# A change to a kernel

A Trainium2 kernel in Tile. Each change is traced through the code before it is run; then its result is given, and at the end why.

## The kernel

This version passes the check below. Parts that the changes do not touch are left out, as marked.

~~~python
import itertools
from contextlib import ExitStack
import numpy as np
import concourse.bass as bass
import concourse.tile as tile
from concourse import mybir
from concourse.bass import ds, ts
from concourse.masks import make_identity
from concourse._compat import with_exitstack
FP = mybir.dt.float32
FR = mybir.dt.float32r
AF = mybir.ActivationFunctionType
ALU = mybir.AluOpType
PSUM = bass.MemoryType.PSUM
DRAM = bass.MemoryType.DRAM
P = 128
H = 32
HD = 32
# ... lines 19 to 50 left out
):
    nc = tc.nc
    B, S, D = x.shape
    INTER = wg_t.shape[1]
    KC = D // P
    NT = S // P
    NIC = (INTER + P - 1) // P
    NMOD = wmod.shape[1] // D
    HALF = D // 2
    const = ctx.enter_context(tc.tile_pool(name="const", bufs=1))
    dram = ctx.enter_context(tc.tile_pool(name="dram", bufs=1, space=DRAM))
# ... lines 62 to 80 left out
    for h in range(H):
        r0 = (h % 4) * HD
# ... lines 83 to 90 left out
    with tc.tile_pool(name="prep", bufs=1) as prep, tc.tile_pool(
        name="wmod", bufs=4
    ) as wmp, tc.tile_pool(name="prep_ps", bufs=6, space=PSUM) as pps, tc.tile_pool(
# ... lines 94 to 160 left out
    def normalize(dst, t, small, nm):
        st = small.tile([P, 2, 6], FP, tag="st", name=f"st_{nm}")
# ... lines 163 to 182 left out
    with tc.tile_pool(name="qkv", bufs=1) as qkvp:
        for b in range(B):
# ... lines 185 to 187 left out
            with tc.tile_pool(name="hT", bufs=1) as hp, tc.tile_pool(
                name="wq", bufs=12
            ) as wqp, tc.tile_pool(name="xin", bufs=2) as xp, tc.tile_pool(
                name="raw", bufs=2
            ) as rawp, tc.tile_pool(name="qsmall", bufs=4) as sm, tc.tile_pool(
                name="mm_ps", bufs=2, space=PSUM
            ) as mmp, tc.tile_pool(name="tp_ps", bufs=4, space=PSUM) as tpp:
# ... lines 195 to 243 left out
            with tc.tile_pool(name="wo", bufs=1) as wop, tc.tile_pool(
                name="att", bufs=3
            ) as ap_, tc.tile_pool(name="tok", bufs=2) as tkp, tc.tile_pool(
                name="asmall", bufs=4
            ) as sm, tc.tile_pool(name="sc_ps", bufs=2, space=PSUM) as scp, tc.tile_pool(
                name="pt_ps", bufs=2, space=PSUM
            ) as ptp, tc.tile_pool(name="av_ps", bufs=2, space=PSUM) as avp:
                wo = wop.tile([P, KC, D], FP, tag="wo", name=f"wo_{b}")
# ... lines 252 to 256 left out
                def scores(qt, h):
                    if h == 0:
                        ao = tkp.tile([P, D], FP, tag="ao", name=f"ao_{b}_{qt}")
                        sums = sm.tile([P, H], FP, tag="sums", name=f"sums_{b}_{qt}")
# ... lines 261 to 263 left out
                    W = (qt + 1) * P
                    r0, k = (h % 4) * HD, h // 4
# ... lines 266 to 317 left out
                def project(qt):
                    ao, _, xr, _ = rowt.pop(qt)
# ... lines 320 to 351 left out
    with tc.tile_pool(name="ffn", bufs=1) as fp, tc.tile_pool(name="fsmall", bufs=3) as sm:
        x2 = [fp.tile([P, D], FP, tag=f"x2_{t}", name=f"x2_{t}") for t in range(B * NT)]
        h2T = [fp.tile([P, KC, 512], FP, tag=f"h2T_{g}", name=f"h2T_{g}") for g in range(B * S // 512)]
        gb = [fp.tile([P, D], FP, tag=f"gb{b}", name=f"gb{b}") for b in range(B)]
        with tc.tile_pool(name="xn", bufs=2) as xp, tc.tile_pool(
            name="tp2_ps", bufs=4, space=PSUM
        ) as tpp, tc.tile_pool(name="gb_ps", bufs=1, space=PSUM) as gbp:
# ... lines 359 to 374 left out
        with tc.tile_pool(name="wgu", bufs=2) as wp, tc.tile_pool(
            name="wd", bufs=2
        ) as wdp, tc.tile_pool(name="act", bufs=3) as acp, tc.tile_pool(
            name="gu_ps", bufs=2, space=PSUM
        ) as gup, tc.tile_pool(name="dn_ps", bufs=4, space=PSUM) as dnp:
# ... lines 380 to 391 left out
            for i in range(NIC):
# ... lines 393 to 401 left out
                wd = wdp.tile([P, D], FP, tag="wd", name=f"wd_{i}")
# ... lines 403 to 408 left out
                for tb in range(B * S // 512):
                    gp = gup.tile([P, 512], FP, tag="gp", name=f"gp_{i}_{tb}")
                    up = gup.tile([P, 512], FP, tag="up", name=f"up_{i}_{tb}")
                    for ps, w in ((gp, wg), (up, wu)):
                        for k in range(KC):
                            nc.tensor.matmul(
                                ps[0:n, :], w[:, k, 0:n], h2T[tb][:, k, :],
# ... lines 416 to 426 left out
                    if pending is not None:
# ... lines 428 to 431 left out
def kernel_body(
# ... lines 433 to 440 left out
    wout_t: bass.AP,
    wg_t: bass.AP,
    wu_t: bass.AP,
    wd_t: bass.AP,
# ... lines 445 to 450 left out
):
    nc = tc.nc
    B, S, D = x.shape
    INTER = wg_t.shape[1]
    KC = D // P
    NT = S // P
    NIC = (INTER + P - 1) // P
    NMOD = wmod.shape[1] // D
    HALF = D // 2
    QB = 512
    flag = ctx.enter_context(tc.tile_pool(name="flag", bufs=1))
# ... lines 462 to 470 stand in the diff
    dram = ctx.enter_context(tc.tile_pool(name="dram", bufs=1, space=DRAM))
    x1_dram = [
        dram.tile([P, D], FP, tag=f"x1_{t}", name=f"x1_{t}") for t in range(B * NT)
    ]
    hop_dram = [
        [dram.tile([P, 7, KC // 2, P], FP, tag=f"hop_{b}_{j}", name=f"hop_{b}_{j}") for j in range(NT // 2)]
        for b in range(B)
# ... lines 478 to 483 left out
    ao_dram = [
        [dram.tile([P, KC, QB], FP, tag=f"ao_{b}_{qb}", name=f"ao_{b}_{qb}") for qb in range(S // QB)]
        for b in range(B)
    ]
    wt_dram = [
        dram.tile([P, 4, KC // 2, HALF], FP, tag=f"wt_{r}", name=f"wt_{r}") for r in range(4)
    ]
    sum_dram, rec_dram = (
        [
            [dram.tile([H, QB], FP, tag=f"{n}_{b}_{qb}", name=f"{n}_{b}_{qb}") for qb in range(S // QB)]
# ... lines 494 to 499 left out
    PAIRS = [(r, P) for r in range(0, INTER - 2 * P + 1, 2 * P)]
    if INTER % (2 * P):
        PAIRS.append((INTER // (2 * P) * 2 * P, INTER % (2 * P) // 2))
    NPR = len(PAIRS)
    WHOLE = 2 * (INTER // (2 * P))
    assert INTER % 2 == 0 and 2 * NPR == NIC and PAIRS[-1][1] > 64 and B == 2
    hop2_dram = [dram.tile([P, 7, KC // 2, NJ, P], FP, tag=f"hs_{b}", name=f"hs_{b}") for b in range(B)]
    wd_dram = [dram.tile([P, 2, D], FP, tag=f"wd_{p}", name=f"wd_{p}") for p in range(NPR)]
    act_dram = [dram.tile([P, NJ, 2, NIC, P], FP, tag=f"act_{b}", name=f"act_{b}") for b in range(B)]
# ... lines 509 to 516 left out
    kw = const.tile([P, NT, H], FP, name="kw")
    with tc.tile_pool(name="kwp", bufs=1) as kwp:
        for span, e, h0, h1 in ((128, 7, 0, 4), (256, 6, 4, 8), (QB, 4, 8, H)):
# ... lines 520 to 526 left out
    NR_ = H * QB // P
    most = const.tile([P, NR_], FP, name="most")
    nc.gpsimd.memset(most, 1.0)
    least_r = const.tile([P, NR_], FP, name="least_r")
# ... lines 531 to 538 left out
    MC = 32
# ... lines 540 to 550 left out
    def mod_vectors(g, ps, pool, psum_tile, adrow=None):
# ... lines 552 to 559 left out
        for m in (2 * g, 2 * g + 1):
            if m in (1, 4):
                nc.vector.tensor_scalar_add(modt[:, m], modt[:, m], 1.0)
            if m in gate_dram:
                r0 = (m - 2 * g) * 2 * MC
# ... lines 565 to 582 left out
    qpools = [
        early.enter_context(tc.tile_pool(name=n, bufs=k))
        for n, k in (("a", 2), ("w", 1), ("raw", 4), ("part", 1), ("qs", 1), ("xin", 2), ("qsmall", 2))
    ]
    with tc.tile_pool(name="prep", bufs=1) as prep, tc.tile_pool(
        name="wmod", bufs=2 * KC
    ) as wmp, tc.tile_pool(name="prep_ps", bufs=1, space=PSUM) as pps:
# ... lines 590 to 616 left out
    def normalize(tiles, outs, small, nm):
        n = len(tiles)
        mv = small.tile([P, n, 2], FP, tag="mv", name=f"mv_{nm}")
        for m, t in enumerate(tiles):
            st = small.tile([P, 2, 6], FP, tag=f"st{m}", name=f"st_{nm}_{m}")
# ... lines 622 to 624 left out
        def rest_():
            ve = small.tile([P, n], FP, tag="ve", name=f"ve_{nm}")
            nc.vector.tensor_scalar_add(ve, mv[:, :, 1], EPS)
            lv = small.tile([P, n], FP, tag="lv", name=f"lv_{nm}")
            ln = nc.scalar.activation(lv, mv[:, :, 1], AF.Ln, bias=eps_t)
            if last_exp[0] is not None:
                behind(ln, last_exp[0])
            rstd = small.tile([P, n], FP, tag="rstd", name=f"rstd_{nm}")
            nc.scalar.activation(rstd, lv, AF.Exp, scale=-0.5)
            fix = small.tile([P, n], FP, tag="fix", name=f"fix_{nm}")
            nc.vector.tensor_mul(fix, rstd, rstd)
            nc.vector.tensor_mul(fix, fix, ve)
            nc.vector.tensor_scalar(fix, fix, -0.5, 1.5, ALU.mult, ALU.add)
            nc.vector.tensor_mul(rstd, rstd, fix)
            for m, (t, o) in enumerate(zip(tiles, outs)):
# ... lines 640 to 651 left out
    class Banks:
        def __init__(self, two, others):
            self.two, self.others = two, others
            self.at = self.nt = self.made = 0
            self.seen = -1
        def pair(self):
            self.at ^= 1
            return self.two[self.at], self.two[1 - self.at]
        def fresh(self):
            return len(self.others) > 1 or self.made != self.seen
        def turn(self):
            self.seen = self.made
            self.nt = (self.nt + 1) % len(self.others)
            return self.others[self.nt]
    SEVEN = (
        ("x", "A11", "B11", "P1"), ("y", "A12", "B21", "P2"), ("x", "S2", "T2", "U2"),
        ("y", "S1", "T1", "P5"), ("x", "S3", "T3", "U3"), ("y", "S4", "B22", "P53"),
        ("x", "A22", "T4", "U6"),
    )
    QUAD = {"P2": (0, 0), "P53": (0, 1), "U6": (1, 0), "U3": (1, 1)}
    MATE = {"P2": "P1", "P53": "U2", "U3": "P5"}
    SLOT = {q: i for i, q in enumerate(("A11", "A12", "S3", "A22", "S1", "S2", "S4"))}
    def sums_a(a, e0, e1):
        v = {q: a[:, i] for q, i in SLOT.items()}
        e0.tensor_add(v["S1"], v["S3"], v["A22"])
        e0.tensor_sub(v["S2"], v["S1"], v["A11"])
        e1.tensor_sub(v["S3"], v["A11"], v["S3"])
# ... lines 679 to 689 stand in the diff
        }
        def load(q):
            if q in BLOCKS:
                kh, n = BLOCKS[q]
                nc.sync.dma_start(
                    bt[q], w[ds(kh * D // 2, D // 2), ds(n * HALF, HALF)].rearrange("(k p) f -> p k f", p=P)
                )
            elif made:
                nc.sync.dma_start(bt[q], sums[:, PARTS[q]])
        for q in order:
            load(q)
            if halfway is not None and q == order[0]:
                halfway()
        if not made:
            for k in range(KC // 2):
                nc.vector.tensor_sub(bt["T1"][:, k], bt["B12"][:, k], bt["B11"][:, k])
                nc.vector.tensor_sub(bt["T2"][:, k], bt["B22"][:, k], bt["T1"][:, k])
            for k in range(KC // 2):
                nc.gpsimd.tensor_sub(bt["T3"][:, k], bt["B22"][:, k], bt["B12"][:, k])
            for k in range(KC // 2):
                nc.gpsimd.tensor_sub(bt["T4"][:, k], bt["B21"][:, k], bt["T2"][:, k])
            for q in ("T1", "T2", "T3", "T4"):
                nc.sync.dma_start(sums[:, PARTS[q]], bt[q])
        return bt
    def seven(a, bt, banks, read, between, grain):
        x, y = banks.pair()
        for c_, qa, qb_, q in SEVEN:
            bank = x if c_ == "x" else y
            first = q in ("P1", "P2", "P5")
            for j in range(KC // 2):
                matmul(
                    bank, a(qa, j), bt[qb_][:, j, :],
                    start=(first and j == 0), stop=(j == KC // 2 - 1), skip_group_check=True,
# ... lines 723 to 727 left out
            read(q, bank)
# ... lines 729 to 731 left out
    def turned(tile_, t_bank, dst, mul, add, g, shared=True):
# ... lines 733 to 735 left out
        for j in range(4):
            k = 4 * g + j
            if j % 2 == 0 or not shared:
                nc.vector.tensor_scalar(dst(k), tp[:, j, :], mul(k), add(k), ALU.mult, ALU.add)
            else:
                last_act[0] = nc.scalar.activation(
                    dst(k), tp[:, j, :], AF.Identity, scale=mul(k), bias=add(k)
# ... lines 743 to 746 left out
    class Todo:
        def __init__(self, banks):
            self.banks, self.list, self.due = banks, [], None
        def first(self, go, now):
# ... lines 751 to 759 left out
        def add(self, go):
            self.list.append(go)
# ... lines 762 to 798 left out
    def projections(b, pools, banks, places, extra=None, other=None, side=lambda n, e: None):
        ap_, wp_, rawp, partp, qsp, xp, sm = pools
# ... lines 801 to 804 left out
        for part in range(3):
            bt = weights_b(wp_, wqkv_t[:, ts(part, D)], f"{b}_{part}", wt_dram[part], other, b == 0 and part == 1)
# ... lines 807 to 863 left out
    settled = set()
    def width(qb, jb):
        return (qb + 1) * QB - max(qb * QB, jb * P)
    def unit_us(b, qb, k, jb):
        n, span, end = width(qb, jb), SPAN.get(k, QB), (qb + 1) * QB
        y0 = end - n
        parts = [y + span - max(y, y0) for y in range(y0 // span * span, end, span)]
        return 0.5 * (0.4 + sum(1.2 + 4 * 0.39 * w / 512 for w in parts) - (0.25 + 0.8 * n / 512))
    GROUPS = [(b, qb, k) for b in range(B) for qb in range(S // QB) for k in range(KC)]
    UNITS = [(b, qb, k, jb) for b, qb, k in GROUPS for jb in range(4 * qb + 4)]
    def attention(pools, adders, banks):
        chp, prp, rsp, scp, avp = pools
# ... lines 876 to 890 left out
        def scores(b, qb, k, jb):
            qc, kc, _ = chunks[b, qb, k]
            y0 = max(qb * QB, jb * P)
# ... lines 894 to 897 left out
            first = None
            for half in (1, 0):
# ... lines 900 to 904 left out
                for g in range(2):
                    r0 = (2 * half + g) * HD
                    ins = matmul(
                        sp[:, g, 0:n], kc[r0 : r0 + HD, ts(jb, P)], qc[r0 : r0 + HD, ds(y0 - qb * QB, n)],
                        start=True, stop=True,
                    )
                    if first is None:
                        first = ins
                    else:
                        behind(ins, first)
                out_[half] = (sp, p)
            for half in range(2):
                sp, p = out_[half]
                for g in range(2):
                    h_ = 4 * k + 2 * half + g
                    for y in range(y0 // span * span, end, span):
                        lo, hi = max(y, y0) - y0, y + span - y0
# ... lines 922 to 925 left out
                if jb * P >= qb * QB:
# ... lines 927 to 931 left out
        def weigh(b, qb, k, jb, ps):
            y0 = max(qb * QB, jb * P)
            n = (qb + 1) * QB - y0
            off = y0 - qb * QB
            last = 4 * qb + 3
            if jb == 0:
                acc[0] = avp.tile([P, QB], FP, tag="av", name=f"av_{b}_{k}_{qb}")
                acc[1] = ps
            vs = chunks[b, qb, k][2][:, jb, :]
            for g in range(4):
                matmul(
                    acc[0][ts(g, HD), ds(off, n)], vs[:, ts(g, HD)], ps[g // 2][:, g % 2, 0:n],
                    start=(jb == 0), stop=(jb == last),
                )
            if jb == last:
                ao = rsp.tile([P, QB], FP, tag="ao", name=f"aot_{b}_{k}_{qb}")
                nc.scalar.copy(ao, acc[0])
                nc.sync.dma_start(ao_dram[b][qb][:, k, :], ao)
            if jb:
                for half in range(2):
                    dst = acc[1][half][:, :, ds(off, n)]
                    adders[b](half, jb).tensor_add(dst, dst, ps[half][:, :, 0:n])
        def settle(b, qb, k, ps):
            sm = banks.turn()
            for g in range(4):
# ... lines 957 to 978 stand in the diff
        for i, u in enumerate(UNITS + [None] * (LAG + 2)):
            if u is not None:
                queue.append((*u, scores(*u)))
                yield unit_us(*u)
            if due and (due[0][0] + 1 == i or due[0][0] == i and banks.fresh()):
                settle(*due.pop(0)[1:])
                yield 1.2
            if i >= LAG and queue:
                b, qb, k, jb, ps = queue.pop(0)
                weigh(b, qb, k, jb, ps)
                if jb == 4 * qb + 3:
                    due.append((i + 1, b, qb, k, acc[1]))
                    yield from chunk(GROUPS.index((b, qb, k)) + 2)
                yield unit_us(b, qb, k, jb)
    def together(att, dense, share):
        a = d = 0.0
        live = True
        for us in itertools.chain([0.0], att):
            more = us is None
            assert live or not more
            a += us or 0.0
            while live and (more or d < share(a)):
                us = next(dense, -1.0)
                if us is None:
# ... lines 1003 to 1005 left out
                d += us
                more = False
        for _ in dense:
            pass
    def alone(dense):
        for _ in dense:
# ... lines 1012 to 1018 stand in the diff
        nc.gpsimd.tensor_sub(t["T4"], b21, t["T2"])
        t.update(B11=b11, B21=b21, B22=b22)
        for i, q in enumerate(TOKEN_OPS):
            nc.sync.dma_start(hop2_dram[b][:, i, :, j], t[q])
    def out_weights(i, pool):
        w = pool.tile([P, 5, HALF], FP, tag="wos", name=f"wos_{i}")
        for kh in range(2):
            nc.sync.dma_start(w[:, 2 * kh : 2 * kh + 2], wout_t[ds((kh * 4 + i) * P, P), :].rearrange("p (n e) -> p n e", n=2))
        nc.gpsimd.tensor_sub(w[:, 0], w[:, 1], w[:, 0])
        nc.gpsimd.tensor_sub(w[:, 4], w[:, 3], w[:, 0])
        nc.gpsimd.tensor_sub(w[:, 1], w[:, 3], w[:, 1])
# ... lines 1030 to 1047 stand in the diff
        blocks = (
            (0, 0, "A11", nc.vector), (0, 1, "A12", nc.gpsimd), (1, 1, "A22", nc.vector), (1, 0, "A21", nc.gpsimd),
        )
        for m, kh, q, eng in blocks:
            nc.sync.dma_start(a[q], ao_dram[b][qb][:, ds(kh * 4, 4), ds(y0 + m * P, P)])
        yield
        for m, kh, q, eng in blocks:
            eng.tensor_mul(a[q], a[q], rb[:, ds(kh * 4, 4), ts(m, P)])
        nc.vector.tensor_add(a["S1"], a["A21"], a["A22"])
        nc.vector.tensor_sub(a["S2"], a["S1"], a["A11"])
        a["S3"] = a["A21"]
        nc.gpsimd.tensor_sub(a["S3"], a["A11"], a["A21"])
        nc.gpsimd.tensor_sub(a["S4"], a["A12"], a["S2"])
        made[b, j] = a
        yield
    def operands(b, j, *args):
        alone(operand(b, j, *args))
        return made[b, j]
    made = {}
    gates = {}
    def output(b, js, pools, banks, bt, todo, keep, q0=1, after=None):
        gap_, ap_, tkp, partp, hbp, sm = pools
        while (b, 2 * js[0] * P // QB) not in settled:
            yield None
        if b not in gates:
            gates[b] = gap_.tile([P, D], FP, tag="ga", name=f"ga_{b}")
            nc.sync.dma_start(gates[b], gate_dram[2][b].partition_broadcast(P))
        ga = gates[b]
        for j in js:
            while (b, 2 * j * P // QB) not in settled:
                yield None
            qts = (2 * j, 2 * j + 1)
            a = made.get((b, j)) or operands(b, j, ap_)
            xs = []
            for m in range(2):
                xr = tkp.tile([P, D], FP, tag="xr", name=f"xr_{b}_{qts[m]}")
# ... lines 1084 to 1088 left out
            def ahead(e):
                if e == 2 and nxt not in made and not step and (nxt[0], 2 * nxt[1] * P // QB) in settled:
                    step[0] = operand(*nxt, ap_)
                    next(step[0])
                elif e == 6 and step and nxt not in made:
                    next(step[0])
            def read(q, bank):
                if q in ("P1", "U2", "P5"):
                    part_t[q] = partp.tile([P, 512], FP, tag=q, name=f"o{q}_{b}_{j}")
                    nc.scalar.copy(part_t[q], bank)
                    return
                m, n = QUAD[q]
                yg = part_t[MATE.get(q, "P5")]
                if q == "U6":
                    nc.vector.tensor_mul(yg, ga[:, ts(n, HALF)], bank)
                else:
                    nc.vector.tensor_add(yg, yg, bank)
                    nc.gpsimd.tensor_mul(yg, yg, ga[:, ts(n, HALF)])
                nc.gpsimd.tensor_add(xs[m][:, ts(n, HALF)], xs[m][:, ts(n, HALF)], yg)
            yield from seven(lambda q, i: a[q][:, i, :], bt, banks, read, todo.places(q0, 1, ahead), 2)
            yield from todo.run(len(todo.list), True)
            if after is not None and j == NJ - 1:
# ... lines 1111 to 1114 left out
            todo.first(normalize(xs, xn, sm, f"f{b}_{j}"), b == 1 and j >= NJ // 2 - 1)
            h2 = keep(b, j)
            for m in range(2):
                for g in range(2):
                    def go(bank, m=m, g=g, xn=xn, h2=h2, j=j):
                        turned(
                            xn[m], bank, lambda k: h2[:, k, m, :],
                            lambda k: modt[:, 4, k, b : b + 1], lambda k: modt[:, 3, k, b : b + 1], g, q0 == 3,
                        )
                        if (m, g) == (1, 1):
# ... lines 1125 to 1131 stand in the diff
        return nc.gpsimd if half and jb % 2 else nc.vector
    def in_range():
        nc.vector.tensor_scalar(most, most, RS_MAX, None, ALU.is_le)
        nc.vector.tensor_scalar(least_r, least_r, RS_MIN, None, ALU.is_ge)
# ... lines 1136 to 1142 stand in the diff
        nc.vector.tensor_scalar(total, total, 0.0, None, ALU.is_equal)
        nc.vector.tensor_mul(total, total, fine)
        lows = psp("lows")[0:1, 0:P]
        transpose(lows, total, ident)
        least = pool.tile([1, 1], FP, name="least")
        nc.vector.tensor_reduce(least, lows, mybir.AxisListType.X, ALU.min)
        bad = pool.tile([1, 1], FP, name="bad")
# ... lines 1150 to 1152 left out
    bankp = late_pools.enter_context(tc.tile_pool(name="bank", bufs=1, space=PSUM, side="right"))
    three = [bankp.tile([P, 512], FP, tag=f"bank{i}", name=f"bank{i}") for i in range(3)]
    with ExitStack() as st:
        five = st.enter_context(tc.tile_pool(name="five", bufs=1, space=PSUM))
        wmr = st.enter_context(tc.tile_pool(name="wmr", bufs=6))
        mrw = st.enter_context(tc.tile_pool(name="mrw", bufs=1))
        wosp = st.enter_context(tc.tile_pool(name="wos", bufs=1))
        nxp = st.enter_context(tc.tile_pool(name="next", bufs=1))
        wxp = st.enter_context(tc.tile_pool(name="wx", bufs=1, side="right"))
# ... lines 1162 to 1165 left out
        sums = {g: more[g - 1] for g in range(1, NMOD // 2)}
        pieces = [(g, k, n0) for k in range(KC) for g in sums for n0 in (0, 2)]
# ... lines 1168 to 1170 left out
        def late(todo, n):
            for i in left[:n]:
                def go(bank, i=i):
# ... lines 1174 to 1176 left out
                    mod_product(sums[g], loaded.pop(0), k, n0)
                todo.add(go)
            del left[:n]
        def vectors(todo):
# ... lines 1181 to 1186 left out
            for r, v in ((R_AG, ag), (R_AU, au)):
                late_load(rows[r : r + WHOLE, :], v[0 : WHOLE * P].rearrange("(k p) -> k p", p=P))
                if WHOLE < NIC:
                    n = PAIRS[-1][1]
                    late_load(
                        rows[r + WHOLE : r + NIC, 0:n], v[WHOLE * P : INTER].rearrange("(k p) -> k p", p=n)
                    )
            def go(bank):
                transpose(bank[:, 0:P], rows, ident)
                nc.vector.tensor_copy(vt, bank[:, 0:NR])
                nc.vector.tensor_scalar_mul(vt[:, R_QW : R_QB + KC], vt[:, R_QW : R_QB + KC], SCALE)
            todo.add(go)
        def extra(todo, n):
# ... lines 1200 to 1212 left out
            if n == 9:
                assert not left
                for g, ps in sums.items():
                    todo.add(
                        lambda bank, g=g, ps=ps: mod_vectors(
                            g, ps, mrw, bank.rearrange("p (r c) -> p r c", r=4), adrow
# ... lines 1219 to 1227 left out
    apools = [
        att.enter_context(tc.tile_pool(name=n, bufs=k, side="right"))
        for n, k in (("chunk", 2), ("prob", 6), ("rs", 1))
    ] + [
        att.enter_context(tc.tile_pool(name=n, bufs=k, space=PSUM))
# ... lines 1233 to 1235 left out
    low = ctx.enter_context(ExitStack())
    ost = ctx.enter_context(ExitStack())
    right = {}
    def keep(b, j):
        return right["hb"].tile([P, KC, 2, P], FP, tag="h2", name=f"h2t_{b}_{j}")
    out_args = []
    def dense_work():
# ... lines 1243 to 1260 stand in the diff
    att_us = [
        sum(2 * unit_us(*u) for u in UNITS if u[0] == b) + 1.2 * len(GROUPS) / B for b in range(B)
    ]
    def share(a):
        if a < att_us[0]:
            return LEAD + DENSE0 * a / (0.98 * att_us[0])
        return LEAD + DENSE0 + DENSE1 * max(a - att_us[0] - 8.0, 0.0) / (att_us[1] - 8.0)
    together(attention(apools, (halves, mostly), banks), dense_work(), share)
    att.close()
    opools, _, bt, todo, _ = out_args
    in_range()
# ... lines 1272 to 1280 stand in the diff
        st = []
        for kh in range(2):
            t = stp.tile([P, 2, KC // 2, 2 * P], FP, tag="wst", name=f"wst_{p}_{kh}")
            for i, w_t in enumerate((wg_t, wu_t)):
                eng.dma_start(
                    t[:, i, :, 0 : 2 * n],
                    w_t[ds(kh * D // 2, D // 2), ds(r0, 2 * n)].rearrange("(k p) f -> p k f", p=P),
                )
            st.append(t)
        return st
    staged = [stage(0)]
    hs_tiles = {}
    def tokens_in(b, i, eng=nc.sync):
        t = hs_tiles[b, i]
        raw = right["raw"].tile([P, KC // 2, NJ * P], FP, tag="traw", name=f"traw_{b}_{i}")
        eng.dma_start(raw, hop2_dram[b][:, i].rearrange("p k j t -> p k (j t)"))
        nc.scalar.copy(t[:, 0], raw)
# ... lines 1298 to 1307 left out
    def first_tokens():
        ost.close()
        right["raw"] = gu.enter_context(tc.tile_pool(name="traw", bufs=2, side="right", reuse_waits="tile"))
        hsp = gu.enter_context(tc.tile_pool(name="hs", bufs=1, side="right", reuse_waits="tile"))
# ... lines 1312 to 1314 left out
    low.close()
    late_pools.close()
    last_read = [None]
    def hold(ins):
        if last_read[0] is not None:
            behind(ins, last_read[0])
        return ins
    def ternary(w, at, pool):
        junk = pool.tile([P, 2048], mybir.dt.bfloat16, tag="junk", name=f"junk_{at}")
        n = w.shape[0]
        shape = list(w.shape[1:])
        j = junk[0:n, 0 : int(np.prod(shape))]
        if len(shape) > 1:
            j = j.rearrange("p (a b) -> p a b", a=shape[0])
        hold(nc.vector.scalar_tensor_tensor(
            j, w, 0.0, w, ALU.is_gt, ALU.not_equal, accum_out=count_a[0:n, at : at + 1]
        ))
        hold(nc.vector.tensor_scalar(
            j, w, -1.0, None, ALU.is_equal, ALU.add, accum_out=count_b[0:n, at : at + 1]
        ))
    def exact(t, at, bank, pool):
        matmul(bank, ident_r, t, start=True, stop=True)
        junk = pool.tile([P, 2048], mybir.dt.bfloat16, tag="junk", name=f"probe_{at}")[:, 0:512]
        nc.vector.scalar_tensor_tensor(
            junk, bank, 1.0, t.bitcast(FP), ALU.mult, ALU.not_equal, accum_out=count_a[:, at : at + 1]
        )
    if True:
        turns = [0]
        ffp.append(ff.enter_context(tc.tile_pool(name="ff_b", bufs=1, space=PSUM)))
        def ffbank(nm):
            turns[0] += 1
            i = (turns[0] - 1) % 8
            return ffp[i // 4].tile([P, 512], FP, tag=f"ff{i}", name=nm)
        hsp = gu.enter_context(tc.tile_pool(name="hs6", bufs=1, side="right", reuse_waits="tile"))
        jkp = ff.enter_context(tc.tile_pool(name="junk", bufs=1))
        with gu:
            W_ORDER = ("A11", "A12", "S2", "S1", "S3", "S4", "A22")
            token_tiles([5, 6], hsp)
            def weight_operands(p, st, b):
                n = PAIRS[p][1]
                raw = {
                    q: st[kh].rearrange("p a k f -> p (a k) f")[:, :, ds(m * n, n)]
                    for q, m, kh in (("A11", 0, 0), ("A12", 0, 1), ("A21", 1, 0), ("A22", 1, 1))
                }
                W = {q: wsp.tile([P, 2, KC // 2, P], FR, tag=f"w{q}", name=f"w{q}_{b}_{p}") for q in W_ORDER}
                f = {q: v.rearrange("p a k f -> p (a k) f")[:, :, 0:n] for q, v in W.items()}
                g = {q: v.bitcast(FP) for q, v in f.items()}
                nc.scalar.copy(f["A11"], raw["A11"])
                nc.scalar.copy(f["A12"], raw["A12"])
                nc.gpsimd.tensor_add(f["S1"], raw["A21"], raw["A22"])
                nc.gpsimd.tensor_sub(f["S2"], g["S1"], raw["A11"])
                nc.gpsimd.tensor_sub(f["S3"], raw["A11"], raw["A21"])
                nc.gpsimd.tensor_sub(f["S4"], raw["A12"], g["S2"])
                nc.scalar.copy(f["A22"], raw["A22"])
                if b == (p == 0):
                    for kh in range(2):
# ... lines 1371 to 1376 stand in the diff
                if b:
                    for i in range(7):
                        tokens_in(b, i)
                for p in range(NPR):
                    n = PAIRS[p][1]
                    if p == 1:
                        pinned[0] = True
# ... lines 1384 to 1400 stand in the diff
                            ps = bank[mat, c_]
                            for k in range(KC // 2):
                                for hl in range(2):
                                    matmul(
                                        ps[0:n], W[qa][:, i, k, 0:n], tiles[e][:, hl, k, :],
                                        start=(q in ("P1", "P2", "P5") and k == 0 and hl == 0),
                                        stop=(k == KC // 2 - 1 and hl == 1), skip_group_check=True,
                                    )
                            if q in ("P1", "U2", "P5"):
                                part[mat, q] = ptp.tile([P, 512], FP, tag=f"{mat}{q}", name=f"{mat}{q}_{b}_{p}")
                                nc.scalar.copy(part[mat, q][0:n], ps[0:n])
# ... lines 1412 to 1429 stand in the diff
                            ins = nc.vector.scalar_tensor_tensor(
                                u[0:n], done["u"][0:n], vt[0:n, R_AU + ib : R_AU + ib + 1], g[0:n], ALU.mult, ALU.mult
                            )
                            if q == "U6":
                                last_read[0] = ins
                            nc.sync.dma_start(
                                act_dram[b][0:n, :, h, ib, :], u[0:n].rearrange("p (j t) -> p j t", j=NJ)
                            )
            for b in range(B):
                pinned[0] = b > 0
# ... lines 1440 to 1466 stand in the diff
                        lo = lop[h].tile([P, NIC, P], FR, tag="alo", name=f"lo_{b}_{t}")
                        for v in ((slice(0, P), slice(0, WHOLE)), (slice(0, n1), slice(WHOLE, NIC))):
                            nc.scalar.copy(hi[v[0], v[1]], a[v[0], v[1]])
                            nc.vector.tensor_sub(lo[v[0], v[1]], a[v[0], v[1]], hi[v[0], v[1]].bitcast(FP))
                        if (b, t) == (0, 0):
                            more_wd(range(NPR))
                            for b_ in range(B):
                                gb.append(gbp.tile([P, D], FP, name=f"gb{b_}"))
                                nc.scalar.dma_start(gb[b_], gate_dram[5][b_].partition_broadcast(P))
                        pss = [ffbank(f"dn_{b}_{t}_{n}") for n in range(2)]
                        for ib in range(NIC):
                            rows = PAIRS[ib // 2][1]
                            for s_, src_ in enumerate((hi, lo)):
                                for n in range(2):
                                    matmul(
                                        pss[n], src_[0:rows, ib, :], wd[ib // 2][0:rows, ib % 2, ts(n, HALF)],
                                        start=(ib == 0 and s_ == 0), stop=(ib == NIC - 1 and s_ == 1),
                                    )
                        x1 = xp1.tile([P, D], FP, tag="x1", name=f"x1_{b}_{t}")
                        nc.sync.dma_start(x1, x1_dram[b * NT + t])
                        y = yp.tile([P, D], FP, tag="y", name=f"y_{b}_{t}")
                        for n in range(2):
                            nc.vector.tensor_mul(y[:, ts(n, HALF)], pss[n], gb[b][:, ts(n, HALF)])
                            nc.gpsimd.tensor_add(y[:, ts(n, HALF)], y[:, ts(n, HALF)], x1[:, ts(n, HALF)])
                            nc.sync.dma_start(out[b, ts(t, P), ts(n, HALF)], y[:, ts(n, HALF)])
# ... lines 1492 to 1498 stand in the diff
    ff.close()
    work.close()
    wrong = nc.values_load(bad_i[0:1, 0:1], min_val=0, max_val=1)
    with tc.If(wrong > 0):
        general_block(
            tc, x, wqkv_t, q_ln_w, q_ln_b, k_ln_w, k_ln_b, wout_t, wg_t, wu_t, wd_t,
# ... lines 1505 to 1523 left out
def kernel(**inputs):
# ... lines 1525 to 1538 left out
    args.append(nc.dram_tensor("out_0_dram", shape, FP, kind="ExternalOutput").ap())
# ... lines 1540 to 1543 left out
~~~

## The check

Each version is built for the chip and then run in the instruction-level simulator with its race detector on. The run must end, and the outputs must be finite and agree with the reference within bounds. A version can fail by a data race, a semaphore race, a deadlock, NaN or inf, wrong values, a read of memory that it has not written, or a refusal by the build. The simulator fills memory that was never written with NaN and refuses most reads of bytes that still belong to an earlier tile. Tile gives a tile its slot at its first write; tiles of one tag take their slots in the order in which the code first writes them, while other ready work may be reordered; a deadlock over slots is found when the kernel is built.

## Change 1, to the kernel above

~~~diff
--- before.py
+++ after.py
@@ -462,9 +462,9 @@
     bad_i = flag.tile([1, 1], mybir.dt.int32, name="bad_i")
     fine = flag.tile([P, 1], FP, name="fine")
     NCOUNT = 2 * ((INTER + 2 * P - 1) // (2 * P)) + (INTER + 2 * P - 1) // (2 * P)
-    count_a = flag.tile([P, NCOUNT + 4], FP, name="count_a")
+    count_a = flag.tile([P, NCOUNT + 2], FP, name="count_a")
     nc.vector.memset(count_a, 0.0)
-    count_b = flag.tile([P, NCOUNT + 4], FP, name="count_b")
+    count_b = flag.tile([P, NCOUNT + 2], FP, name="count_b")
     nc.vector.memset(count_b, 0.0)
     work = ctx.enter_context(ExitStack())
     const = work.enter_context(tc.tile_pool(name="const", bufs=1))
@@ -679,11 +679,11 @@
         e1.tensor_sub(v["S4"], v["A12"], v["S2"])
     PARTS = {"T4": 0, "T1": 1, "T2": 2, "T3": 3}
     BLOCKS = {"B11": (0, 0), "B12": (0, 1), "B21": (1, 0), "B22": (1, 1)}
-    def weights_b(pool, w, nm, sums, other=None, swap=False, first=None, halfway=None):
+    def weights_b(pool, w, nm, sums, other=None, swap=False, halfway=None):
         made = other is None
         order = ("B11", "B21", "T2", "T1", "T3", "B22", "T4") if made else ("B11", "B21", "B12", "B22", "T1", "T2", "T3", "T4")
         bt = {
-            q: (other if q == "B12" or q == "B22" and swap else first if first and q == "B11" else pool).tile(
+            q: (other if q == "B12" or q == "B22" and swap else pool).tile(
                 [P, KC // 2, HALF], FP, tag=f"w{q}", name=f"w{q}_{nm}"
             )
             for q in (reversed(order) if made else order)
@@ -957,22 +957,33 @@
                 matmul(
                     sm[ts(g, HD), :], ones[:, 0:HD], ps[g // 2][:, g % 2, :], start=True, stop=True
                 )
+            if (b, qb, k) == GROUPS[-1]:
+                rl = right["last"]
+                nc.vector.reciprocal(rl, sm)
+                for c in range(0, QB, NR_):
+                    nc.vector.tensor_tensor(most, most, rl[:, c : c + NR_], ALU.max)
+                    nc.vector.tensor_tensor(least_r, least_r, rl[:, c : c + NR_], ALU.min)
+                settled.add((b, qb))
+                return
             rs = rsp.tile([P, QB], FP, tag="rs", name=f"rs_{b}_{k}_{qb}")
             nc.vector.tensor_copy(rs, sm)
             nc.sync.dma_start(
                 sum_dram[b][qb][4 * k : 4 * k + 4, :], rs.rearrange("(g r) q -> g r q", g=4)[:, 0, :]
             )
-            if k == KC - 1:
-                reciprocals(b, qb)
-        def reciprocals(b, qb):
+            if (b, qb, k + 1) == GROUPS[-1]:
+                reciprocals(b, qb, H - 4)
+            elif k == KC - 1:
+                reciprocals(b, qb, H)
+                settled.add((b, qb))
+        def reciprocals(b, qb, n):
             flat = "h (c q) -> (h c) q"
-            rc = rsp.tile([P, NR_], FP, tag="rc", name=f"rc_{b}_{qb}")
-            nc.sync.dma_start(rc, sum_dram[b][qb].rearrange(flat, q=NR_))
+            m = n * QB // NR_
+            rc = rsp.tile([P, NR_], FP, tag="rc", name=f"rc_{b}_{qb}")[0:m]
+            nc.sync.dma_start(rc, sum_dram[b][qb][0:n].rearrange(flat, q=NR_))
             nc.vector.reciprocal(rc, rc)
-            nc.vector.tensor_tensor(most, most, rc, ALU.max)
-            nc.vector.tensor_tensor(least_r, least_r, rc, ALU.min)
-            nc.sync.dma_start(rec_dram[b][qb].rearrange(flat, q=NR_), rc)
-            settled.add((b, qb))
+            nc.vector.tensor_tensor(most[0:m], most[0:m], rc, ALU.max)
+            nc.vector.tensor_tensor(least_r[0:m], least_r[0:m], rc, ALU.min)
+            nc.sync.dma_start(rec_dram[b][qb][0:n].rearrange(flat, q=NR_), rc)
         yield from chunk(0)
         yield from chunk(1)
         queue, due = [], []
@@ -1012,7 +1023,7 @@
             pass
     def token_operands(b, j, h2, pool):
         b11, b12, b21, b22 = (h2[:, ds(kh * KC // 2, KC // 2), m, :] for kh in range(2) for m in range(2))
-        t = {q: pool.tile([P, KC // 2, P], FP, tag=f"t{q}", name=f"t{q}_{b}_{j}") for q in ("T1", "T2", "T3", "T4")}
+        t = {q: pool.tile([P, KC // 2, P], FP, tag=f"t{q}", name=f"t{q}_{b}_{j}") for q in ("T4", "T3", "T2", "T1")}
         nc.vector.tensor_sub(t["T1"], b12, b11)
         nc.vector.tensor_sub(t["T2"], b22, t["T1"])
         nc.gpsimd.tensor_sub(t["T3"], b22, b12)
@@ -1030,18 +1041,21 @@
         nc.gpsimd.tensor_sub(w[:, 2], w[:, 2], w[:, 4])
         for r, at in ((2, 4), (1, 0), (3, 1), (0, 2)):
             nc.sync.dma_start(wt_dram[3][:, r, i], w[:, at])
-    def operand(b, j, ap_, own=None):
+    def operand(b, j, ap_):
         qb, y0 = 2 * j * P // QB, 2 * j * P % QB
-        rb = ap_.tile([P, KC, 2 * P], FP, tag="rb", name=f"rb_{b}_{j}")
+        at, low_ = ap_
+        rb = at.tile([P, KC, 2 * P], FP, tag="rb", name=f"rb_{b}_{j}")
+        nk = KC - 1 if (b, qb, KC - 1) == GROUPS[-1] else KC
         for g in range(4):
             nc.sync.dma_start(
-                rb[ts(g, HD)],
-                rec_dram[b][qb].rearrange("(k g) q -> g k q", g=4)[g][:, ds(y0, 2 * P)].partition_broadcast(HD),
+                rb[ts(g, HD), 0:nk],
+                rec_dram[b][qb].rearrange("(k g) q -> g k q", g=4)[g][0:nk, ds(y0, 2 * P)].partition_broadcast(HD),
             )
+        if nk < KC:
+            nc.scalar.copy(rb[:, nk], right["last"][:, ds(y0, 2 * P)])
         a = {
-            q: (ap_ if q == "S4" or own is None else own).tile(
-                [P, KC // 2, P], FP, tag=q, name=f"ao{q}_{b}_{j}",
-                bufs=2 if q in ("A21", "A22") and own is None else None,
+            q: (low_ if q in ("A22", "S1", "S2", "S4") else at).tile(
+                [P, KC // 2, P], FP, tag=q, name=f"ao{q}_{b}_{j}", bufs=2 if q in ("A21", "A22") else None,
             )
             for q in ("A11", "A12", "A21", "A22", "S1", "S2", "S4")
         }
@@ -1125,7 +1139,8 @@
                             token_operands(b, j, h2, hbp)
                     todo.add(go)
     OUT_US = 112.0
-    LEAD, DENSE0, DENSE1 = 16.0, 345.0, 133.0
+    LEAD, DENSE0, DENSE1 = 16.0, 345.0, 161.0
+    SPARE = 1920
     def halves(half, jb):
         return (nc.vector, nc.gpsimd)[half]
     def mostly(half, jb):
@@ -1136,7 +1151,7 @@
         nc.vector.tensor_mul(most, most, least_r)
         nc.vector.tensor_reduce(fine, most, mybir.AxisListType.X, ALU.min)
     def verdict(pool, psp):
-        seen = pool.tile([P, NCOUNT + 4], FP, name="seen")
+        seen = pool.tile([P, NCOUNT + 2], FP, name="seen")
         nc.vector.tensor_sub(seen, count_a, count_b)
         total = pool.tile([P, 1], FP, name="total")
         nc.vector.tensor_reduce(total, seen, mybir.AxisListType.X, ALU.add)
@@ -1243,18 +1258,19 @@
         yield from dense0
         yield from projections(1, qpools, banks, 1)
         early.close()
-        osm, hbp, tkp, gap_, partp, wop, aop, w1p = [
+        osm, hbp, tkp, lastp, gap_, partp, lowp, wop, aop = [
             st_.enter_context(tc.tile_pool(name=n, bufs=k))
             for st_, n, k in (
-                (low, "osmall", 1), (low, "hb", 1), (low, "tok", 4),
-                (ost, "oga", 1), (ost, "opart", 1), (ost, "wo", 1), (ost, "ao", 1), (ost, "w1", 1),
+                (low, "osmall", 1), (low, "hb", 1), (low, "tok", 4), (ost, "last", 1),
+                (ost, "oga", 1), (ost, "opart", 1), (ost, "aolow", 1), (ost, "wo", 1), (ost, "ao", 1),
             )
         ]
+        right["last"] = lastp.tile([P, QB], FP, name="last")
+        lastp.tile([P, SPARE], FP, name="spare")
+        aop = (aop, lowp)
         right["hb"] = hbp
         opools = (gap_, aop, tkp, partp, hbp, osm)
-        bt = weights_b(
-            wop, wout_t, "o", wt_dram[3], first=w1p, halfway=lambda: operands(0, 0, aop)
-        )
+        bt = weights_b(wop, wout_t, "o", wt_dram[3], halfway=lambda: operands(0, 0, aop))
         out_args.extend((opools, banks, bt, Todo(banks), keep))
         yield from output(0, range(NJ), *out_args)
         yield from output(1, range(NJ // 2), *out_args)
@@ -1272,9 +1288,9 @@
     ff = ctx.enter_context(ExitStack())
     gu = ctx.enter_context(ExitStack())
     ffp = [ff.enter_context(tc.tile_pool(name="ff_a", bufs=1, space=PSUM))]
-    stp, wsp, ptp, grp, urp = (
+    stp, wsp, ptp = (
         gu.enter_context(tc.tile_pool(name=n, bufs=k, side="right", reuse_waits="tile"))
-        for n, k in (("wst", 2), ("wops", 1), ("fpart", 1), ("gres", 2), ("ures", 3))
+        for n, k in (("wst", 2), ("wops", 1), ("fpart", 1))
     )
     def stage(p, eng=nc.sync):
         r0, n = PAIRS[p]
@@ -1371,6 +1387,7 @@
                         v = st[kh].rearrange("p a k f -> p (a k) f")[:, :, 0 : 2 * n]
                         ternary(v, 2 * p + kh, jkp)
                 return W
+            down_checks = ({NPR - 1: [0]}, {p: [p + 1] for p in range(NPR - 1)})
             def gate_up(b):
                 st = staged
                 tiles = [hs_tiles[b, i] for i in range(7)]
@@ -1384,17 +1401,15 @@
                     if p + 1 < NPR or b + 1 < B:
                         st.append(stage((p + 1) % NPR))
                     W = weight_operands(p, st.pop(0), b)
-                    if b == 1:
-                        r0 = PAIRS[p][0]
-                        t = stp.tile([P, 2, D], FP, tag="wst", name=f"wdst_{p}")
+                    for p_ in down_checks[b].get(p, ()):
+                        r0, n = PAIRS[p_]
+                        t = stp.tile([P, 2, D], FP, tag="wst", name=f"wdst_{p_}")
                         nc.sync.dma_start(t[0:n], wd_t[ds(r0, 2 * n), :].rearrange("(m p) e -> p m e", p=n))
-                        ternary(t[0:n].rearrange("p m e -> p (m e)"), 2 * NPR + p, jkp)
-                        nc.sync.dma_start(wd_dram[p][0:n], t[0:n])
+                        ternary(t[0:n].rearrange("p m e -> p (m e)"), 2 * NPR + p_, jkp)
+                        nc.sync.dma_start(wd_dram[p_][0:n], t[0:n])
+                    n = PAIRS[p][1]
                     bank = {(mat, c_): ffbank(f"{mat}{c_}_{b}_{p}") for mat in "gu" for c_ in "xy"}
                     part = {}
-                    if (b, p) == (0, 4):
-                        for i, mat in enumerate("gu"):
-                            exact(tiles[0][:, i, 0], NCOUNT + i, bank[mat, "y"], jkp)
                     for e, (c_, qa, qb_, q) in enumerate(SEVEN):
                         done = {}
                         for i, mat in enumerate("gu"):
@@ -1412,18 +1427,17 @@
                             elif q == "U6":
                                 done[mat] = ps
                             else:
-                                t = (grp if mat == "g" else urp).tile(
-                                    [P, 512], FP, tag=mat, name=f"{mat}{q}r_{b}_{p}"
-                                )
-                                last_read[0] = nc.vector.tensor_add(t[0:n], part[mat, MATE[q]][0:n], ps[0:n])
+                                t = part[mat, MATE[q]]
+                                last_read[0] = nc.vector.tensor_add(t[0:n], t[0:n], ps[0:n])
                                 done[mat] = t
                         if q in QUAD:
                             m, h = QUAD[q]
                             ib = 2 * p + m
                             g, u = done["g"], done["u"]
                             if q == "U6":
-                                g = grp.tile([P, 512], FP, tag="g", name=f"g{q}r_{b}_{p}")
-                                u = urp.tile([P, 512], FP, tag="u", name=f"u{q}r_{b}_{p}")
+                                g, u = (
+                                    ptp.tile([P, 512], FP, tag=f"{mat}{q}", name=f"{mat}{q}_{b}_{p}") for mat in "gu"
+                                )
                             nc.scalar.activation(
                                 g[0:n], done["g"][0:n], AF.Silu, scale=vt[0:n, R_AG + ib : R_AG + ib + 1]
                             )
@@ -1440,27 +1454,28 @@
                 gate_up(b)
             pinned[0] = True
         with ExitStack() as dn:
-            aip, hip0, lop0, hip1, lop1, gbp, wdp, xp1, yp = (
+            aip, lop0, hip0, hip1, lop1, gbp, wdp, xp1, yp = (
                 dn.enter_context(tc.tile_pool(name=n, bufs=k, side="right", reuse_waits="tile"))
                 for n, k in (
-                    ("ain", 2), ("ahi0", 1), ("alo0", 1), ("ahi1", 1), ("alo1", 1), ("gb", 1), ("wd", 1),
+                    ("ain", 1), ("alo0", 1), ("ahi0", 1), ("ahi1", 1), ("alo1", 1), ("gb", 1), ("wd", 1),
                     ("x1in", 2), ("yout", 2),
                 )
             )
             hip, lop = (hip0, hip1), (lop0, lop1)
             dlp = jkp
+            ains = [aip.tile([P, NIC, P], FP, tag=f"ain{i}", name=f"ain{i}") for i in (1, 0)][::-1]
             wd = [wdp.tile([P, 2, D], FR, tag=f"wd{p}", name=f"wd_{p}") for p in reversed(range(NPR))][::-1]
             gb = []
             def more_wd(which):
                 for p in which:
                     n = PAIRS[p][1]
-                    nc.sync.dma_start(wd[p][0:n].bitcast(FP), wd_dram[p][0:n])
+                    (nc.scalar if 0 < p < 8 else nc.sync).dma_start(wd[p][0:n].bitcast(FP), wd_dram[p][0:n])
             n1 = PAIRS[-1][1]
             for b in range(B):
                 for j in range(NJ):
                     for h in range(2):
                         t = 2 * j + h
-                        a = aip.tile([P, NIC, P], FP, tag="ain", name=f"a_{b}_{t}")
+                        a = ains[h] if b == j == 0 else aip.tile([P, NIC, P], FP, tag=f"ain{h}", name=f"a_{b}_{t}")
                         nc.scalar.dma_start(a[:, 0:WHOLE], act_dram[b][:, j, h, 0:WHOLE])
                         nc.scalar.dma_start(a[0:n1, WHOLE:NIC], act_dram[b][0:n1, j, h, WHOLE:NIC])
                         hi = hip[h].tile([P, NIC, P], FR, tag="ahi", name=f"hi_{b}_{t}")
@@ -1492,7 +1507,7 @@
                         if (b, t) == (0, 0):
                             for i, src_ in enumerate((hi, lo)):
                                 exact(
-                                    src_[:, 0:4].rearrange("p k t -> p (k t)"), NCOUNT + 2 + i, ffbank(f"probe{2 + i}"), dlp
+                                    src_[:, 0:4].rearrange("p k t -> p (k t)"), NCOUNT + i, ffbank(f"probe{2 + i}"), dlp
                                 )
                         if (b, t) == (1, 2):
                             verdict(dlp, ffbank)
~~~

### Trace

1. The hunks, in order.
- `count_a`, `count_b`: width `NCOUNT + 4` becomes `NCOUNT + 2`.
- `weights_b`: `first` is dropped, so B11 comes from `pool`.
- `settle`, `reciprocals`: the last group writes `right["last"]` from PSUM `sm`; a row count `n` is added.
- `token_operands`: tile creation order is reversed.
- `operand`: two pools; `rb` loads `0:nk`; ScalarE fills slice `nk`.
- `DENSE1` 133 to 161; `SPARE = 1920`.
- `verdict`: `seen` narrows.
- `dense_work`: pools `last` and `aolow` added, `w1` removed.
- Pools `gres`, `ures` removed.
- `down_checks` moves the tag `wst` tiles `wdst`; probes at (0, 4) removed.
- `gate_up`: adds go in place into `part`; new tags `gU6`, `uU6`.
- Down stage: `ain` becomes two tags of one buffer; some `wd` loads move to ScalarE.
- `exact` columns become `NCOUNT + i`.

2. Shapes. `H * HD` gives D = 1024, KC = 8, HALF = 512. `NR_ = 32 * 512 // 128 = 128`. S and INTER are not printed; `GROUPS[-1]` is (1, S/QB − 1, 7). With q = `INTER // 256` and a remainder, NPR = q + 1 and NCOUNT = 3·NPR.

3. Do the count columns fit? `ternary` uses `2 * p + kh` up to 2·NPR − 1 and `2 * NPR + p_` up to NCOUNT − 1. `exact` uses NCOUNT and NCOUNT + 1, the last two columns. Both tiles are zeroed by `memset`, and `seen` has the same width.

4. The partial reciprocals. At k = 6 of the last block, `(b, qb, k + 1) == GROUPS[-1]` gives n = 28 and m = 28·512/128 = 112. `settle` for k = 0..6 has written rows `4 * k : 4 * k + 4` of `sum_dram`, rows 0..27, exactly `[0:n]`. `rc`, `most[0:m]` and `least_r[0:m]` all start at partition 0. For any other block k = 6 matches neither branch and k = 7 runs the full 128 partitions and sets `settled`.

5. The last group. The four matmuls write `sm[ts(g, HD), :]`, covering 128 partitions, with head 28 + g's sum on each partition of quadrant g. `nc.vector.reciprocal(rl, sm)` has one PSUM input on VectorE and an fp32 SBUF output. The loop c = 0, 128, 256, 384 reads [128, 128] slices matching `most`. These VectorE instructions share tiles, so Tile orders them. Does `right["last"]` exist by then? `dense_work` sets it right after `early.close()`, before `output(0, ...)`, and `share` asks for 361 µs of dense work by the end of batch 0's attention; the last settle is at the end of batch 1. Is pool `last` still open? It sits on `ost`, which `first_tokens` closes after attention.

6. `operand` for the last block. nk = 7. The view `(k g) q -> g k q` at `[g][0:7]` reads rows 4k + g ≤ 27, all written in step 4. `rb[:, 7]` is [128, 256] and takes `last[:, ds(y0, 256)]` with y0 = 0 or 256, inside 512 columns. Partition group g then holds head 28 + g, the layout the broadcast gave. `operand` is reached only after `(b, qb) in settled`, which the last group adds after the reciprocal is traced. For other blocks nk = 8 and no copy is issued.

7. Does a caller still pass `own=` or a single pool? The printed calls `operands(0, 0, aop)`, `operands(b, j, ap_)` and `operand(*nxt, ap_)` all carry the tuple `(aop, lowp)`. Lines 1298 to 1307 and 1312 to 1314 are left out. A21 and A22 keep `bufs=2`, now in separate pools; every tag keeps its count.

8. Space. Per partition: `w1` (16 KiB) moves into `wo`; `last` adds 2048 B, `spare` up to 7680 B and is never written or read. In the FFN, `gres` and `ures` (10 KiB) go and two 2 KiB tags come; `ain` stays two tiles. The total cannot be formed. With B11 in `wop`, bufs 1, this call makes one tile per tag, and `halfway` still follows the B11 load.

9. `wst` slots, two buffers, in batch 0. Each trip begins by writing `stage(p + 1)`, two tiles, which need both slots. They wait for the reads of stage p, traced in `weight_operands(p)` afterwards. Is that a cycle? Those reads go to tiles W and `junk` and need no `wst` slot. For its slots W(p) waits on the matmuls of trip p − 1. At p = NPR − 1 the order is S(0)a, S(0)b for batch 1, then `wdst_0`. `wdst_0` takes the slot of S(0)a, released after `weight_operands(0, ..., 1)`. The condition `b == (p == 0)` holds for (b = 1, p = 0), so that call runs `ternary` on S(0)a and S(0)b.

10. `ternary` makes a tile of tag `junk` in `jkp`, bufs 1, first written by its VectorE instruction. The trace order is now: `junk_{2*NPR}` from `ternary(wdst_0)` in trip (0, NPR − 1), then `junk_0` and `junk_1` in `weight_operands(0, ..., 1)`. Tiles of one tag are first written in code order, so `junk_0` follows `junk_{2*NPR}`.

11. The chain. The load into `wdst_0` needs a `wst` slot. It is first written after S(0)a and S(0)b, which fill both slots. Either slot is released only after all its readers, among them `ternary(v, 2 * p + kh, jkp)` for kh = 0 and 1, writing `junk_0` and `junk_1`. Those come after `junk_{2*NPR}`, whose first write reads `t[0:n]`, that is `wdst_0`. The cycle closes: `wdst_0` waits on S(0), S(0) on `junk_0`, `junk_0` on `junk_{2*NPR}`, and that on `wdst_0`.

12. Why did the old placement escape it? With `b == 1`, `wdst_p` followed stage p + 1, whose readers in batch 1 with p + 1 ≥ 1 fail `b == (p == 0)` and write no `junk`; at p = NPR − 1 no stage preceded it. The new batch 1 trips, `wdst_{p+1}` after stage p + 1, have that same safe form. Only (0, NPR − 1) puts `wdst` behind the one batch 1 stage that feeds `ternary`. The printed `st.append(stage((p + 1) % NPR))` under `b + 1 < B` confirms that stage is traced first.

13. The rest, briefly. Coverage: `wdst_0` plus p + 1 for p = 0..NPR − 2 writes every `wd_dram`, and `n = PAIRS[p][1]` is restored. In-place adds: P2 onto P1, P53 onto U2, U3 onto P5, each part used once, and U6 reads `ps` into fresh tiles. `ains[h]` are first written at b = j = 0 before later tiles of `ain{h}`. The `wd` loads are fp32 to a fp32 view, legal from ScalarE. `token_operands` has four separate tags, so creation order is harmless.

14. Weighing. The attention, count and down-stage changes close in steps 3 to 8 and 13. The slot cycle of step 11 rests on printed lines and holds on every schedule, and it should be found at build. A space refusal from `spare` is possible but unsupported by any total. The forecast is a deadlock over `wst` and `junk` slots.

Verdict before the run: it deadlocks (chance of passing: 14 in 100).

### Result

The version deadlocked.

~~~text
DeadlockException: Deadlock detected!
Tile wdst_0_10763 (needed by I-10764, InstDMACopy from kernel.py::1407) is waiting for a slot of tag 'wst' of pool 'wst' (bufs=2); all of that tag's slots are held by wst_0_0_10737, wst_0_1_10740.
If the tiles on a line above must be live at the same time, raise bufs= for their tag or give some of them another tag.
  line 1555, in kernel: with tile.TileContext(nc) as tc:
~~~

## Trying a fix

Steps 9 to 11 found this cycle. The message's `wdst_0_10763` is the `wdst_0` of trip (0, NPR - 1); the holders `wst_0_0_10737` and `wst_0_1_10740` are its two S(0) tiles, with `bufs=2`. The line at fault is `down_checks`: `{NPR - 1: [0]}` must move.

~~~diff
--- before.py
+++ after.py
@@ -1388,5 +1388,5 @@
                         ternary(v, 2 * p + kh, jkp)
                 return W
-            down_checks = ({NPR - 1: [0]}, {p: [p + 1] for p in range(NPR - 1)})
+            down_checks = ({}, {p: [p + 1] if p else [0, 1] for p in range(NPR - 1)})
             def gate_up(b):
                 st = staged
~~~

In trip (1, 0) `junk_0` and `junk_1` are traced before `wdst_0` and `wdst_1`. Those two take the slots of stage 1, whose batch 1 readers write no `junk`, so no edge leads back. All `wd_dram` parts are still written, and the last trip stays free of a check. The new risk is two checks in one trip before stage 2, and a later fault that the deadlock hid; neither shows in the printed lines. Chance of passing: 86 in 100.

The patched version passed the check.

The run confirms that the patch cures the deadlock for the check and that two checks in trip (1, 0) fit; the patched version was not run on a chip. It gives up the batch 0 placement of `wdst_0`, while the last batch 1 trip stays free of a check. In the cause, "must move" is too strong: a separate tag for the `junk` tile of the `wdst` checks would also cut the edge, though no run tried it or its space.

## Why change 1 failed

By the rule printed with the check, tiles of one tag are first written in code order. It applies twice here, to `wst` and to `junk`, and together the two orders close the cycle. Before the change the `wdst` tiles stood only under `b == 1`, where every stage traced ahead of them in the same trip had p + 1 ≥ 1 and its batch 1 readers fed no `ternary`; the batch 1 readers of stage 0 do feed it, but they were traced before the first `wdst` tile.

On a chip. The build stops while the instructions are being ordered, so no program exists and nothing reaches a chip.

The trace in hindsight. The forecast was right. Step 11 decided it, with steps 9 and 10 giving the write order of the `wst` and `junk` tiles. The message names only the `wst` wait; the return edge through `junk` comes from the code, and the patched version's pass agrees with it. One number is false: step 8 gives `w1` 16 KiB, but the one tile printed for it, B11 of shape `[P, KC // 2, HALF]` in fp32, takes 4 · 512 · 4 B = 8 KiB per partition; the forecast does not rest on it. Step 7 rested on left-out callers, step 5 on the timing of `share`, and step 8 formed no total. The patched version differs from the failing one only in the `down_checks` line, so in the simulator its pass settles those three doubts and the space doubt over `spare` in step 14. The trace named no second fault, and none showed.

To carry over. When a change adds a tile to a tag whose slots are all taken by a prefetch traced just before it, list the readers that must finish to free those slots and check whether any of them is ordered, through the first-write order of another tag, whatever its number of buffers, or through any other dependency, behind a reader of the new tile.
